# A change to a kernel

A Trainium2 kernel in raw Bass. Each change is traced through the code before it is run; then its result is given, and at the end why.

## The inputs

The reference program's inputs, by name, type and shape:

~~~text
x: float32 [3125, 48]
src: int32 [103125]
dst: int32 [103125]
edge_attr_40: float32 [103125, 40]
edge_weight: float32 [103125]
node_type_119: int32 [3125]
node_vec: float32 [3125]
L1_gnn_W1: float32 [48, 40]
L1_gnn_b1: float32 [48]
L1_gnn_W2: float32 [48, 48]
L1_gnn_b2: float32 [48]
L1_gnn_emb: float32 [119, 32]
L1_gnn_adaptW: float32 [32, 32]
L1_gnn_gamma: float32 [48]
L1_gnn_beta: float32 [48]
~~~

## The kernel

This version passes the check below. Parts that the changes do not touch are left out, as marked.

~~~python
import numpy as np
import concourse.bass as bass
import concourse.mybir as mybir
from contextlib import ExitStack
F32 = mybir.dt.float32
F16 = mybir.dt.float16
BF16 = mybir.dt.bfloat16
F8 = mybir.dt.float8e4
I32 = mybir.dt.int32
ALU = mybir.AluOpType
ACT = mybir.ActivationFunctionType
AX = mybir.AxisListType
NODES, EDGES, FEAT, RBF, TYPES, EMB = 3125, 103125, 48, 40, 119, 32
L = 125
NB = NODES // L
LANES = 128
BATCH = 5
RING = 3
TURNS = 54
CHUNKS = BATCH * RING * TURNS
SLACK = CHUNKS * LANES - EDGES
BE = BATCH * LANES
HALF = -(-BATCH // 2)
# ... lines 24 to 29 stand in the diff
DUMP = CHUNKS - EDGES // LANES
GROUP = 4
GROUPS = BLOCK // GROUP
ALL = NB * GROUPS
PAIRS = BLOCK // 2
PAIR_G = GROUP // 2
CAP = OWN * LANES
# ... lines 37 to 54 left out
REC = FEAT + 3
KEYW = 2 + (GROUP - 1) * REC
OCTETS = -(-ALL // 2)
TW = FEAT + 1 + EMB
GW = TW + EMB
AW = FEAT + 1
HOTW = 3 * GROUP * LANES // 2
MAGIC = 12582912.0
# ... lines 63 to 69 left out
def batches_before(it, k, back):
    at = k - back
# ... lines 72 to 78 left out
def wait(engine, semaphore, count):
    if not (isinstance(count, int) and count <= 0):
        engine.wait_ge(semaphore, count)
def build(nc, src_col, dst_col, src_row, dst_row, weight, attr_t, x, node_type, mult,
          w1t, b1, w2t, b2, emb, emb_t, adapt_t, gamma, beta, out):
    ctx = ExitStack()
    with ctx:
# ... lines 86 to 99 left out
        iota_l = sb("iota_l", [128, LANES], BF16)
        iota_g = sb("iota_g", [128, LANES, GROUP], BF16)
        iota_nb = sb("iota_nb", [128, NB], BF16)
        lane = sb("lane", [128, 1])
        earlier = sb("earlier", [LANES, LANES], BF16)
# ... lines 105 to 111 left out
        w1t_sb = sb("w1t_sb", [SET2 + RBF, SET2 + FEAT])
# ... lines 113 to 119 left out
        keys_or_work = sb("keys_or_work", [LANES, 2 * NB * TW])
# ... lines 121 to 127 left out
        hot = keys_or_work[:, 0:TURN_G * GROUP * LANES].bitcast(BF16).rearrange("p (u a l s) -> p u a l s", u=TURN_G, a=2, s=GROUP)
# ... lines 129 to 132 left out
        edge_f = edges_or_nodes[:, 0:4 * CHUNKS].rearrange("p (i t) -> p i t", i=4)
        kspan = edges_or_nodes[:, 0:2 * turn_words].rearrange("p (u q c) -> p u q c", u=2, c=KEYW)
        hot_words = TURN_G * GROUP * LANES
        assert hot_words + RING * adj_words <= 2 * NB * TW
        adj_s = keys_or_work[:, hot_words:hot_words + RING * adj_words].bitcast(BF16).rearrange("p (k q l) -> p k q l", k=RING, l=LANES)
# ... lines 138 to 143 stand in the diff
        msg = meta_or_parts[:, 0:3 * 2 * GROUP * AW].rearrange("p (u s f) -> p u s f", u=3, s=2 * GROUP)
        room_or_got = sb("room_or_got", [128, CHUNKS * 4])
        room = room_or_got[:, :].rearrange("p (t i) -> p t i", i=4)
        y3 = room_or_got[0:L, 0:NB * FEAT * 3 // 2].bitcast(BF16)
        y3b = y3.rearrange("p (b j f) -> p b j f", j=3, f=FEAT)
        y_low = room_or_got[0:L, NB * FEAT * 3 // 2:NB * FEAT * 5 // 2].rearrange("p (b f) -> p b f", f=FEAT)
        got_at = [0]
        def got_room(words):
            at = got_at[0]
# ... lines 153 to 159 left out
        blk16 = sb("blk16", [LANES, 2, CHUNKS + 2 * BATCH], BF16)
# ... lines 161 to 171 left out
        attr_r = sb("attr_r", [SET2 + RBF, RING, WIDE])
        brow_r = sb("brow_r", [LANES, RING, BE], F16)
        srow_r = sb("srow_r", [NB, RING, BE], F16)
        hid_r = sb("hid_r", [SET2 + FEAT + 1, RING, WIDE])
        rec_r = sb("rec_r", [LANES, 2 * RING, BATCH, REC])
        room_r = sb("room_r", [LANES, RING, BATCH, 4])
        seen_r = sb("seen_r", [NB, RING, BATCH, 2, 2, NB], BF16)
        srct_r = sb("srct_r", [NB, RING, BE], BF16)
        slane_r = sb("slane_r", [LANES, RING, BATCH, LANES], BF16)
        same = sb("same", [LANES, BATCH, LANES], BF16)
        kcur = sb("kcur", [LANES, 2, 2, TURN_G * GROUP], BF16)
        adcw = sb("adcw", [LANES, 2, 2, 2 * GROUP])
        ahead_r = sb("ahead_r", [LANES, RING, BATCH])
        pick = sb("pick", [LANES, BATCH, 2, NB])
        found = sb("found", [LANES, BATCH, 2])
        over_acc = sb("over_acc", [L, AW])
        calc = sb("calc", [LANES, 7, BATCH])
# ... lines 189 to 192 left out
        pos_r = sb("pos_r", [LANES, 2 * RING, BATCH], I32)
# ... lines 194 to 205 left out
        src_by = both[:, 0:half].rearrange("p (b t) -> p b t", b=NB)
        dst_by = both[:, half:2 * half].rearrange("p (b t) -> p b t", b=NB)
        used = [0]
        def carve(rows, words, dt=F32):
            at = used[0]
# ... lines 211 to 215 left out
        blocks_r = carve(LANES, 2 * RING * 2 * BATCH * NB // 2, BF16).rearrange("p (u a c b) -> p u a c b", u=2 * RING, a=2, c=BATCH)
# ... lines 217 to 237 left out
        def bank(b, rows, cols, at=0):
            return banks[0:rows, 512 * b + at:512 * b + at + cols]
        hid_ps = bank(0, SET2 + FEAT, WIDE)
        gate_ps = bank(1, LANES, HALF * 2 * FEAT).rearrange("p (j i f) -> p j i f", j=HALF, i=2)
        seen_ps = bank(2, NB, BATCH * NB).rearrange("p (c b) -> p c b", b=NB)
        found_ps = bank(3, LANES, BATCH * 2 * NB).rearrange("p (c k b) -> p c k b", k=2, b=NB)
# ... lines 244 to 252 left out
            return bank(b, LANES, 3 * width).rearrange("p (j f) -> p j f", j=3)
        names = """keys_in rows_in weight_in small_in gemb_in nodes_in const_made blank_made pads_made
            rows_made row_step rows_stored pairs_done folded_made ranked room_put seen_low over_halved embw_done
            embtab_made embtab_stored emb_gathered blocks_made blocks_put total_done rowtot_made rowpre_done over_made
# ... lines 257 to 263 stand in the diff
            """.split()
        S = {name: sem(name) for name in names}
        blanked = [sem(f"blanked{u}") for u in range(BLANKS_FIRST)]
        batch_in = [sem(f"batch_in{k}") for k in range(RING)]
        stored = [sem(f"stored{r}") for r in range(2 * RING)]
# ... lines 269 to 286 left out
        def all_stored(engine):
            for r in range(2 * RING):
                engine.wait_ge(stored[r], 16 * BATCH * TURNS // 2)
# ... lines 290 to 297 left out
        def overflowing(engine):
            engine.wait_ge(S["many_made"], 2)
            return engine.If(engine.value_load(many_i[0:1, 0:1], min_val=0, max_val=OVER) > 0)
        def over_slots(engine, layer, body, finish=None):
# ... lines 302 to 330 left out
        def adcw_ps(m):
            at = 512 * (4 + m % 2 * 2) + GROUP * GW + 4
# ... lines 333 to 347 left out
        def _(sp):
# ... lines 349 to 424 left out
            def load_col(j, slot, use):
                last = (GROUPS * (j + 1) - 1) // 2
# ... lines 427 to 441 left out
            def load_over(layer):
                def load(o, n):
# ... lines 444 to 446 left out
                    sp.dma_start(o_offs[0:1, :], over_dram[bass.ds(o, 1), :]).then_inc(S["over_in"], 16)
# ... lines 448 to 457 left out
            sp.wait_ge(S["col_done"], 2 * NB)
            all_landed(sp, wide_stored)
            def load_group(n):
                u = n % BUFS
                q, j = place_of(n)
                at = j * GROUPS + q
                wait(sp, S["part_used"], n // 2 - BUFS // 2 + 1)
                sp.dma_start(ones_pair[:, u, :], ones_dram[:, at * HOTW:(at + 1) * HOTW]).then_inc(recs_in[u // 2], 16)
                sp.dma_start(rec_s[:, u, :, :].rearrange("p s c -> p (s c)"), by_group_of[:, at, :]).then_inc(recs_in[u // 2], 16)
# ... lines 467 to 473 left out
        def _(pool):
# ... lines 475 to 492 left out
            row_f = [keys_or_work[:, (2 + i) * CHUNKS:(3 + i) * CHUNKS] for i in range(2)]
            def row_step(ins):
                ins.then_inc(S["row_step"], 1)
                row_steps.append(ins)
                pool.wait_ge(S["row_step"], len(row_steps))
            pool.wait_ge(S["rows_in"], 32)
            for i in range(2):
                row_step(nc.gpsimd.tensor_copy(row_f[i], krow_i[:, i, :]))
                row_step(nc.gpsimd.tensor_scalar(row_f[i], row_f[i], -float(L // 2), 1.0 / L, ALU.add, ALU.mult))
                row_step(nc.gpsimd.tensor_scalar(row_f[i], row_f[i], MAGIC, MAGIC, ALU.add, ALU.subtract))
# ... lines 503 to 508 stand in the diff
                    rows = min(BLOCK // 2, OVER - q * (BLOCK // 2))
                    at = q * (BLOCK // 2) * LANES
                    pool.dma_start(records[at:at + rows * LANES, :].rearrange("(p r) c -> p r c", p=LANES),
                                   blank[:, 0:rows, :]).then_inc(S["over_blank"], 16)
                pool.dma_start(ends_dram.rearrange("(s d) -> s d", d=NB), ends_sb[:, :]).then_inc(S["ends_stored"], 16)
                pool.wait_ge(S["ends_stored"], 16)
                pool.dma_start(ends_b, ends_dram.rearrange("(a e) -> a e", a=1).to_broadcast([L, NB * NB])).then_inc(S["ends_in"], 16)
# ... lines 516 to 519 left out
            def store_batch(it, k, odd, times):
# ... lines 521 to 528 left out
                pool.wait_ge(S["pos_made"], m + 1)
                pool.wait_ge(S["meta_put"], m + 1)
                pool.nop(nofuse=True)
                for c in range(BATCH):
                    pool.indirect_dma_start(reach, bass.IndirectOffsetOnAxis(ap=pos_r[:, r, c:c + 1], axis=0),
                                            rec_r[:, r, c, :], None).then_inc(stored[r], 16)
# ... lines 535 to 537 left out
            for b in range(NB):
                pool.indirect_dma_start(nemb[:, b, :], None, emb_dram,
                                        bass.IndirectOffsetOnAxis(ap=type_sb[:, b:b + 1], axis=0)).then_inc(S["emb_gathered"], 16)
            def multiply(m):
                u = m % 2
                wait(pool, S["added"], m - 1)
# ... lines 544 to 547 left out
            def split_last(m):
                u, of = m % PARTS, len(octet(m)) * GROUP
                pool.wait_ge(S["mid_made"], m + 1)
                nc.gpsimd.tensor_tensor(part[:, u, 0:of, 2, :], rest[:, m % 2, 0:of, :], part[:, u, 0:of, 1, :], ALU.subtract).then_inc(S["part_made"], 1)
# ... lines 552 to 557 left out
            def split_over(o, n):
# ... lines 559 to 563 left out
                nc.gpsimd.tensor_tensor(rest[:, 0, 0, :], o_msg, hi, ALU.subtract).then_inc(done, 1)
# ... lines 565 to 568 left out
                nc.gpsimd.tensor_tensor(lo, rest[:, 0, 0, :], mid, ALU.subtract).then_inc(S["over_part"], 1)
# ... lines 570 to 572 left out
        def _(act):
            act.wait_ge(S["blank_made"], 2)
            rows = BLOCK // 2 * LANES
            def put_blanks(j):
                wait(act, blanked[j % BLANKS_FIRST], 32 * (j // BLANKS_FIRST))
                for b in (2 * j, 2 * j + 1):
                    act.dma_start(records[OVER * LANES + b * rows:OVER * LANES + (b + 1) * rows, :].rearrange("(p r) c -> p r c", p=LANES),
                                  blank[:, :, :]).then_inc(blanked[j % BLANKS_FIRST], 16)
# ... lines 581 to 587 stand in the diff
            def shadow(it, k):
                n, of = groups_of(it, k)
                act.wait_ge(S["hot_made"], n + of)
                wait(act, wide_stored[k], 16 * (it - LAG))
                act.nop(nofuse=True)
                nc.scalar.activation(wide_s[:, k, 0:of, 0:GROUP * LANES].rearrange("p u (s l) -> p u s l", s=GROUP),
                                     hot[:, 2 * k:2 * k + of, 0, :, :].rearrange("p u l s -> p u s l"), ACT.Copy, saturate=False).then_inc(S["hot_copied"], 1)
                act.wait_ge(S["adj_done"], n + of)
                wait(act, adj_stored[k], 16 * (it - LAG))
                nc.scalar.activation(adj_s[:, k, 0:of * PAIR_G, :], counts_ps[:, 0:of * PAIR_G, :], ACT.Copy).then_inc(S["adj_copied"], 1)
                for p in range(of):
                    act.wait_ge(S["turn_done"], n + p + 1)
                    act.nop(nofuse=True)
                    nc.scalar.activation(wide_s[:, k, p, GROUP * LANES:], turned_ps(p), ACT.Copy, saturate=False).then_inc(S["turn_copied"], 1)
            def sort_step(it, k, odd, times):
                m = it * RING + k
                act.wait_ge(S["seen_done"], m + 1)
                nc.scalar.activation(seen_r[:, k, :, 0, 0, :], seen_ps, ACT.Copy).then_inc(S["seen_put"], 1)
                if isinstance(it, int) and BLANKS_FIRST + m < NB:
                    put_blanks(BLANKS_FIRST + m)
                if k or not isinstance(it, int) or it:
                    put_gates(*batch_before(it, k, odd, times))
                act.wait_ge(S["hid_done"], m + 1)
                nc.scalar.activation(hid_r[0:SET2 + FEAT, k, :], hid_ps, ACT.Silu, bias=b1_sb[:, :]).then_inc(S["silu_done"], 1)
                of = shadowed(it, k, 1)
                if of:
                    shadow(*of)
            def put_gates(it, k, odd, times):
                m, r = it * RING + k, odd * RING + k
                act.wait_ge(S["gate_done"], m + 1)
                wait(act, stored[r], 16 * BATCH * times)
                act.wait_ge(S["meta_put"], m + 1)
                for c in range(BATCH):
                    nc.scalar.activation(rec_r[:, r, c, 0:FEAT], gate_ps[:, c % HALF, c // HALF, :], ACT.Copy,
                                         scale=rec_r[:, r, c, FEAT:FEAT + 1]).then_inc(S["gate_put"], 1)
            turns(act, sort_step)
            put_gates(TURNS - 1, RING - 1, 1, TURNS // 2 - 1)
            def root():
                nonlocal_count[0] += 1
                act.wait_ge(S["root_arg"], nonlocal_count[0])
                nc.scalar.activation(n1[:, 1, :], n1[:, 0, :], ACT.Sqrt).then_inc(S["root_done"], 1)
# ... lines 629 to 632 left out
            for layer in range(2):
                def copy_over(o, n):
                    act.wait_ge(S["over_counts"], n + 1)
                    nc.scalar.activation(o_adj, bank(over_banks(layer)[0], LANES, LANES), ACT.Copy).then_inc(S["over_adj"], 1)
                def over_added(layer):
                    act.wait_ge(S["over_used"], 1 + (layer + 1) * OVER)
                act.wait_ge(S["col_done"], NB * (layer + 1))
                over_slots(act, layer, copy_over, over_added)
                for first, at, of in (LAST_SUMS if layer else [(SUMS[0][g], 5 * g, 1) for g in PIECES]):
                    if layer:
                        act.wait_ge(S["parts_made"], 6)
                    nc.scalar.activation(y_low[:, at:at + 5 * of, :].rearrange("p (k r) f -> p k r f", k=of), sums_in(first, of)[1], ACT.Copy).then_inc(S["low_put"], 1)
            root()
            def copy_got(m):
                u = m % 2
                wait(act, S["prod_made"], 2 * (m - 1))
                for i, n in enumerate(octet(m)):
                    act.wait_ge(S["got_done"], n + 1)
                    nc.scalar.activation(got[:, u, GROUP * i:GROUP * i + GROUP, :], got_ps(m)[:, i, :, AW:GW], ACT.Copy).then_inc(S["got_copied"], 1)
            def make_hi(m):
                of = len(octet(m)) * GROUP
                act.wait_ge(S["msg_made"], m + 1)
                wait(act, S["part_used"], m - PARTS + 1)
                nc.scalar.activation(part[:, m % PARTS, 0:of, 0, :], msg_of(m), ACT.Copy).then_inc(S["hi_made"], 1)
            def make_mid(m):
                of = len(octet(m)) * GROUP
                act.wait_ge(S["rest_made"], m + 1)
                nc.scalar.activation(part[:, m % PARTS, 0:of, 1, :], rest[:, m % 2, 0:of, :], ACT.Copy).then_inc(S["mid_made"], 1)
# ... lines 661 to 667 left out
            def copy_over(o, n):
                act.wait_ge(S["over_turn"], o + 1)
                nc.scalar.activation(o_hot_t, bank(5, LANES, LANES).bitcast(BF16).rearrange("p (a l) -> p a l", a=2),
                                     ACT.Copy).then_inc(S["over_turned"], 1)
                act.wait_ge(S["over_got"], o + 1)
                nc.scalar.activation(o_got, bank(6, LANES, GW), ACT.Copy).then_inc(S["over_got_copied"], 1)
            over_slots(act, 2, copy_over)
            root()
            root()
        @block.tensor
        def _(pe):
            pe.wait_ge(S["small_in"], 16 * 11)
            nc.tensor.matmul(embw_ps, embt_sb[:, :], adapt_sb[:, :], start=True, stop=True).then_inc(S["embw_done"], 1)
# ... lines 681 to 689 stand in the diff
            last.then_inc(S["pairs_done"], 1)
            pe.wait_ge(S["late_made"], 1)
            nc.tensor.matmul(late_ps, ones_l[:, :], late_p[:, :], start=True, stop=True).then_inc(S["late_done"], 1)
            pe.wait_ge(S["folded_made"], 1)
            nc.tensor.matmul(total_ps, fold[:, :], folded[:, :], start=True, stop=True).then_inc(S["total_done"], 1)
# ... lines 695 to 700 stand in the diff
                m = it * RING + k
                r = odd * RING + k
                def count(c, lo, hi):
                    return nc.tensor.matmul(seen_ps[:, lo:hi, :], blocks_r[:, r, 0, c, :],
                                            blocks_r[:, r, 1, c:c + 1, :].to_broadcast([LANES, hi - lo, NB]),
                                            start=False, stop=False, skip_group_check=True)
                pe.wait_ge(S["blocks_put"], m + 1)
                pe.nop(nofuse=True)
                for c in range(BATCH - 1):
                    last = count(c, c + 1, BATCH)
# ... lines 711 to 720 stand in the diff
                pe.wait_ge(S["seen_low"], m + 1)
                pe.wait_ge(S["srct_made"], m + 1)
                wait(pe, S["found_read"], m)
                for c in range(BATCH):
                    for part_of in range(2):
                        last = nc.tensor.matmul(found_ps[:, c, :, :], srct_r[:, k, c * LANES:(c + 1) * LANES], seen_r[:, k, c, part_of, :, :],
                                                start=(part_of == 0), stop=(part_of == 1), skip_group_check=True)
                last.then_inc(S["found_done"], 1)
                for c in range(BATCH):
                    count(c, 0, c + 1)
                if k or not isinstance(it, int) or it:
                    degrees(m - 1, (k - 1) % RING, (r - 1) % (2 * RING))
            def gates(m, k):
                pe.wait_ge(S["silu_done"], m + 1)
                wait(pe, S["gate_put"], BATCH * m)
                for j in range(HALF):
                    last = nc.tensor.matmul(gate_ps[:, j, :, :], hid_r[:, k, j * LANES:(j + 1) * LANES], w2b_sb[:, :],
                                            start=True, stop=True, skip_group_check=True)
                last.then_inc(S["gate_done"], 1)
            def degrees(m, k, r):
                pe.wait_ge(S["slane_made"], m + 1)
                for c in range(BATCH):
                    last = nc.tensor.matmul(deg_ps, slane_r[:, k, c, :], blocks_r[:, r, 0, c, :],
                                            start=False, stop=False, skip_group_check=True)
                last.then_inc(S["deg_done"], 1)
            def shadow(it, k):
                n, of = groups_of(it, k)
                pe.wait_ge(S["hot_made"], n + of)
                wait(pe, S["adj_copied"], batch_of(it, k))
                for p in range(of):
                    for t in range(GROUP):
                        last = nc.tensor.matmul(counts_ps[:, PAIR_G * p + t // 2, :], hot[:, 2 * k + p, 1, :, t // 2 + t % 2 * 2], hot[:, 2 * k + p, 0, :, t // 2 + t % 2 * 2],
                                                start=(t % 2 == 0), stop=(t % 2 == 1), skip_group_check=True)
                    last.then_inc(S["adj_done"], 1)
                wait(pe, S["turn_copied"], n)
                for p in range(of):
                    turned = turned_ps(p).rearrange("p (a s l) -> p a s l", a=2, s=GROUP)
                    for a in range(2):
                        for t in range(GROUP):
                            last = nc.tensor.transpose(turned[:, a, t, :], hot[:, 2 * k + p, a, :, t], ident[:, :])
                    last.then_inc(S["turn_done"], 1)
# ... lines 762 to 774 left out
            def column(layer, i):
# ... lines 776 to 783 left out
                for q in range(PAIRS):
# ... lines 785 to 788 left out
                    last = nc.tensor.matmul(sums[:, FEAT:2 * FEAT], col_r[0:L, slot, q, :], y3[:, j * 3 * FEAT + 2 * FEAT:(j + 1) * 3 * FEAT],
# ... lines 790 to 803 left out
            for layer in range(2):
# ... lines 805 to 815 left out
                def over_step(o, n):
# ... lines 817 to 821 left out
                    y_at, _, _ = over_offsets()
# ... lines 823 to 828 left out
            def gather(m):
                wait(pe, S["msg_made"], m - 1)
                pe.wait_ge(recs_in[m % (BUFS // 2)], 64 * (m // (BUFS // 2)) + 32 * len(octet(m)))
                for i, n in enumerate(octet(m)):
                    u = n % BUFS
                    q, j = place_of(n)
                    for t in range(GROUP):
# ... lines 836 to 839 left out
                        for p in range(3):
                            last = nc.tensor.matmul(got_ps(m)[:, i, t, TW:GW], hot_t[0:L, u, 0, t, :], s3[:, p, b * EMB:(b + 1) * EMB],
                                                    start=(p == 0), stop=(p == 2), skip_group_check=True)
                    last.then_inc(S["got_done"], 1)
            def scatter(m):
# ... lines 845 to 849 left out
                for i, n in enumerate(octet(m)):
# ... lines 851 to 855 left out
                    for t in range(GROUP):
                        mine = part[:, v, GROUP * i + t, :, :]
                        if q == GROUPS - 1 and t % 2:
                            for p in range(3):
                                last = nc.tensor.matmul(extra_ps(j), hot_s[:, u, t, :], mine[:, p, :], start=False, stop=False, skip_group_check=True)
                        else:
                            last = nc.tensor.matmul(couple_ps(q)[:, t % 2, :, :], hot_s[:, u, t, :], mine, start=False, stop=False, skip_group_check=True)
                    if j == NB - 1 and i == 0 and len(octet(m)) == 2:
                        last.then_inc(S["couple_done"], 1)
                last.then_inc(S["part_used"], 1)
# ... lines 866 to 873 left out
            def over_step(o, n):
                pe.wait_ge(S["over_hot"], n + 1)
                turned = bank(5, LANES, LANES).bitcast(BF16).rearrange("p (a l) -> p a l", a=2)
                for a in range(2):
                    last = nc.tensor.transpose(turned[:, a, :], o_hot[:, a, :], ident[:, :])
                last.then_inc(S["over_turn"], 1)
                _, t_at, s_at = over_offsets()
# ... lines 881 to 884 left out
                for j in range(3):
                    last = nc.tensor.matmul(bank(6, LANES, EMB, TW), o_hot_t[0:L, 0, :], s3[:, j, bass.ds(s_at, EMB)],
                                            start=(j == 0), stop=(j == 2), skip_group_check=True)
                last.then_inc(S["over_got"], 1)
# ... lines 889 to 893 left out
        def _(dve):
            steps = [0]
            def link(ins):
                steps[0] += 1
                ins.then_inc(S["step"], 1)
                dve.wait_ge(S["step"], steps[0])
            osteps = [0]
            def olink(ins):
                osteps[0] += 1
                ins.then_inc(S["ostep"], 1)
                dve.wait_ge(S["ostep"], osteps[0])
# ... lines 905 to 909 left out
            V.memset(blank[:, :, FEAT + 1:REC], -1.0).then_inc(S["blank_made"], 1)
            V.memset(hid_r[:, :, :], 1.0).then_inc(S["ones_made"], 1)
            def block_of(out, in_i, key_f, work):
                link(V.tensor_copy(key_f, in_i))
                link(V.tensor_scalar(work, key_f, -float(L // 2), 1.0 / L, ALU.add, ALU.mult))
                link(V.tensor_scalar(out, work, MAGIC, MAGIC, ALU.add, ALU.subtract))
            f = [edge_f[:, i, :] for i in range(4)]
            dve.wait_ge(S["keys_in"], 32)
# ... lines 918 to 926 stand in the diff
            link(V.tensor_tensor(f[1], f[0], f[0], ALU.mult))
            link(V.tensor_scalar(f[0], f[1], REACH * REACH, None, ALU.is_ge))
            V.tensor_reduce(late_p[:, :], f[0], AX.X, ALU.max).then_inc(S["late_made"], 1)
            eye = ident[0:L, 0:L].rearrange("p (b t) -> p b t", t=BATCH)
            V.tensor_reduce(group_of[:, :], eye.rearrange("p b t -> p t b"), AX.X, ALU.add)
            link(V.tensor_reduce(fold[:, :], eye, AX.X, ALU.add))
            link(V.tensor_scalar(f[0], f[0], -1.0, 1.0, ALU.mult, ALU.add))
            for i in range(2):
                V.scalar_tensor_tensor(meta[:, :, 1 + i], blk16[:, i, 0:CHUNKS], -float(L), f[2 + i], ALU.mult, ALU.add).then_inc(S["meta_made"], 1)
            dve.wait_ge(S["meta_made"], 2)
            link(V.tensor_tensor(f[3], sblk, dblk, ALU.is_equal))
            link(V.tensor_scalar(f[1], f[3], float(CAP), float(CAP), ALU.mult, ALU.add))
            link(V.tensor_tensor(room[:, :, 3], f[1], f[0], ALU.mult))
            link(V.scalar_tensor_tensor(room[:, :, 0], sblk, float(NB), dblk, ALU.mult, ALU.add))
            link(V.tensor_scalar(f[1], sblk, float(GROUPS), float(1 - GROUPS * GROUP * LANES), ALU.is_ge, ALU.mult))
            link(V.scalar_tensor_tensor(f[1], sblk, float(GROUP * LANES), f[1], ALU.mult, ALU.add))
            link(V.tensor_scalar(f[2], f[1], float(OVER * LANES), None, ALU.add))
            link(V.scalar_tensor_tensor(room[:, :, 1], dblk, float(BLOCK * LANES), f[2], ALU.mult, ALU.add))
            link(V.tensor_scalar(f[2], f[2], -1.0, float(OVER * LANES + (GROUPS - 1) * GROUP * LANES + 1 - 2 * CAP), ALU.mult, ALU.add))
            link(V.tensor_tensor(room[:, :, 2], f[2], f[3], ALU.mult))
            dve.wait_ge(S["embw_done"], 1)
# ... lines 948 to 964 stand in the diff
            V.tensor_reduce(folded[:, :], counted[:, :, :].rearrange("p c b -> p b c"), AX.X, ALU.add).then_inc(S["folded_made"], 1)
            dve.wait_ge(S["total_done"], 1)
            edges_n, room_n, slots_n, run_n = [count_sb[:, i, :] for i in range(4)]
            link(V.tensor_copy(edges_n, total_ps))
            dve.wait_ge(S["late_done"], 1)
            link(V.tensor_scalar(late_no[:, :], late_ps, 0.5, None, ALU.is_lt))
            link(V.tensor_scalar(room_n, diag_cap[:, :], float(CAP), late_no[:, 0:1], ALU.add, ALU.mult))
            link(V.tensor_tensor(slots_n, edges_n, room_n, ALU.subtract))
            link(V.tensor_scalar(slots_n, slots_n, (LANES - 1) / 2.0, 1.0 / LANES, ALU.add, ALU.mult))
            link(V.tensor_scalar(slots_n, slots_n, MAGIC, MAGIC, ALU.add, ALU.subtract))
# ... lines 975 to 981 left out
            V.tensor_tensor(over_sb[:, :], over_sb[:, :], room_n, ALU.subtract).then_inc(S["over_made"], 1)
# ... lines 983 to 986 left out
            V.tensor_tensor(over_at[1], over_all, over_at[0], ALU.subtract).then_inc(S["over_halved"], 1)
            V.tensor_scalar(ends_sb[:, :], run_n, rowpre_ps, None, ALU.add).then_inc(S["many_made"], 1)
            V.tensor_copy(many_i[:, :], many_ps).then_inc(S["many_made"], 1)
            with overflowing(dve):
                dve.wait_ge(S["ends_in"], 16)
# ... lines 992 to 995 left out
                olink(V.tensor_scalar(srcb, numb, -float(NB // 2), 1.0 / NB, ALU.add, ALU.mult))
                olink(V.tensor_scalar(srcb, srcb, MAGIC, MAGIC, ALU.add, ALU.subtract))
                olink(V.scalar_tensor_tensor(dstb, srcb, -float(NB), numb, ALU.mult, ALU.add))
                g32, at0 = otab[:, 4, :], otab[:, 5, :]
                olink(V.tensor_scalar(work, srcb, -2.0, 0.2, ALU.add, ALU.mult))
                olink(V.tensor_scalar(work, work, MAGIC, MAGIC, ALU.add, ALU.subtract))
                olink(V.tensor_scalar(g32, work, 32.0, None, ALU.mult))
                olink(V.scalar_tensor_tensor(at0, srcb, 2.0 * FEAT, g32, ALU.mult, ALU.add))
                olink(V.tensor_scalar(work, work, 2.5, 5.0 * 512, ALU.is_lt, ALU.mult))
                olink(V.tensor_tensor(work, work, at0, ALU.add))
# ... lines 1006 to 1078 stand in the diff
                wait(dve, S["hot_made"], TURN_G * (it - LAG - 1))
                for a in range(2):
                    V.tensor_copy(kcur[:, odd, a, 0:GROUP * groups].rearrange("p (g s) -> p g s", s=GROUP), kspan[:, odd, 0:groups, a:a + (GROUP - 1) * REC + 1:REC]).then_inc(S["kcur_made"], 1)
                dve.wait_ge(S["kcur_made"], 2 * (it - LAG + 1))
            def make_hots(it, k, odd, times):
                if k == 0:
                    take_keys(it, odd, times)
                n, of = groups_of(it, k)
                wait(dve, S["adj_done"], n - TURN_G + 2)
                wait(dve, S["turn_done"], n - TURN_G + 2)
                wait(dve, S["hot_copied"], batch_of(it, k) - RING + 1)
                for p in range(of):
                    g = 2 * k + p
                    keys = kcur[:, odd, :, GROUP * g:GROUP * g + GROUP].rearrange("p a (o s) -> p a o s", o=1)
                    V.tensor_tensor(hot[:, g, :, :, :], iota_g[:, :, :].rearrange("p (o l) s -> p o l s", o=1).to_broadcast([LANES, 2, LANES, GROUP]),
                                    keys.to_broadcast([LANES, 2, LANES, GROUP]), ALU.is_equal).then_inc(S["hot_made"], 1)
            def put_blocks(m, r):
                V.tensor_tensor(blocks_r[:, r, :, :, :], blk16[:, :, bass.ds(m * BATCH, BATCH)].rearrange("p a (c o) -> p a c o", o=1).to_broadcast([LANES, 2, BATCH, NB]),
                                iota_nb[:, :].rearrange("p (a c b) -> p a c b", a=1, c=1).to_broadcast([LANES, 2, BATCH, NB]), ALU.is_equal).then_inc(S["blocks_put"], 1)
            dve.wait_ge(S["rows_stored"], 32)
# ... lines 1099 to 1105 stand in the diff
                put_blocks(it * RING + k + 2, (odd * RING + k + 2) % (2 * RING))
            turns(dve, batch_step)
            sort_step(TURNS, 0, TURNS % 2, TURNS // 2, front=False)
            for it, k in TAIL[:1]:
                make_hots(it, k, it % 2, it // 2)
            dve.wait_ge(S["deg_done"], TURNS * RING)
            dve.wait_ge(S["nodes_in"], 48)
            def nb(ap, width=FEAT):
                return ap.rearrange("p (b a) -> p b a", a=1).to_broadcast([L, NB, width])
            link(V.tensor_scalar(n1[:, 2, :], deg_ps[0:L], 0.0, None, ALU.is_gt))
            V.tensor_scalar(n1[:, 0, :], deg_ps[0:L], 1.0, None, ALU.max).then_inc(S["root_arg"], 1)
            for it, k in TAIL[1:2]:
                make_hots(it, k, it % 2, it // 2)
            dve.wait_ge(S["root_done"], 1)
# ... lines 1120 to 1124 left out
            def split_y():
# ... lines 1126 to 1128 left out
                V.tensor_tensor(y3b[:, :, 2, :], y_low, y3b[:, :, 1, :], ALU.subtract).then_inc(S["parts_made"], 1)
# ... lines 1130 to 1133 left out
            def over_into(n, width, space, which, most, b):
                at = dve.value_load(o_offs[0:1, which:which + 1], min_val=0, max_val=most)
                dve.wait_ge(S["over_summed"], n + 1)
                V.tensor_reduce(over_acc[:, 0:width], over_sums(width, b)[0:L].rearrange("p j f -> p f j"), AX.X, ALU.add).then_inc(S["acc_step"], 1)
# ... lines 1138 to 1145 left out
            def over_hot(o, n):
                dve.wait_ge(S["over_in"], 32 * n + 32)
                for a in range(2):
                    last = V.tensor_scalar(o_hot[:, a, :], iota_l[:, :], o_rec[:, FEAT + 1 + a:FEAT + 2 + a], None, ALU.is_equal)
                last.then_inc(S["over_hot"], 1)
            def over_done(layer):
                dve.wait_ge(S["over_used"], 1 + (layer + 1) * OVER)
            dve.wait_ge(S["col_done"], NB)
            dve.wait_ge(S["hot_copied"], BATCHES)
            link(V.tensor_tensor(n1[:, 2, :], dinv[:, :], dinv[:, :], ALU.mult))
            over_slots(dve, 0, count_over(0), over_done)
            def read_piece(g):
                hi, low = sums_in(SUMS[0][g], 1)
                mine = t_a[:, 5 * g:5 * g + 5, :]
                dve.wait_ge(S["low_put"], PIECES.index(g) + 1)
                V.tensor_tensor(mine.rearrange("p (k r) f -> p k r f", k=1), hi, y_low[:, 5 * g:5 * g + 5, :].rearrange("p (k r) f -> p k r f", k=1), ALU.add).then_inc(S["piece_read"], 1)
            def split_piece(g):
                mine, scale = t_a[:, 5 * g:5 * g + 5, :], n1[:, 2, 5 * g:5 * g + 5]
# ... lines 1164 to 1169 left out
                V.tensor_tensor(parts[2], low, parts[1], ALU.subtract).then_inc(S["parts_made"], 1)
# ... lines 1171 to 1202 left out
                V.tensor_scalar(n1[:, 0, :], n1[:, 2, :], 1.0 / FEAT, LN_EPS, ALU.mult, ALU.add).then_inc(S["root_arg"], 1)
# ... lines 1204 to 1219 left out
            V.tensor_tensor(t3b[:, 2, :, 0:FEAT], tc3, t3b[:, 1, :, 0:FEAT], ALU.subtract).then_inc(S["parts_made"], 1)
# ... lines 1221 to 1330 left out
~~~

## The check

Each version is built for the chip and then run in the instruction-level simulator with its race detector on. The run must end, and the outputs must be finite and agree with the reference within bounds. A version can fail by a data race, a semaphore race, a deadlock, NaN or inf, wrong values, a read of memory that it has not written, or a refusal by the build. The simulator fills memory that was never written with NaN and refuses most reads of bytes that still belong to an earlier tile.

## Change 1, to the kernel above

~~~diff
--- before.py
+++ after.py
@@ -24,6 +24,7 @@
 SET2 = 64
 WIDE = HALF * LANES
 STRIDE = CHUNKS // BATCH
+FIRST_G = 80
 OWN = 2
 BLOCK = OWN * NB + 2
 SLOTS = NB * BLOCK
@@ -138,6 +139,7 @@
         wide_s, wide_pair = [edges_or_nodes[:, 2 * turn_words:2 * turn_words + RING * wide_words].bitcast(dt).rearrange("p (k u c) -> p k u c", k=RING, u=2) for dt in (F8, BF16)]
         h_sb = edges_or_nodes[0:L, 0:NB * FEAT].rearrange("p (b f) -> p b f", f=FEAT)
         t3 = edges_or_nodes[0:L, NB * FEAT:NB * FEAT + (3 * NB * TW + 1) // 2].bitcast(BF16)[:, 0:3 * NB * TW].rearrange("p (j f) -> p j f", j=3)
+        cut_f = [keys_or_work[:, i * CHUNKS:(i + 1) * CHUNKS] for i in range(4)]
         w_sb = sb("w_sb", [LANES, CHUNKS])
         meta_or_parts = sb("meta_or_parts", [128, CHUNKS * 3])
         meta = meta_or_parts[:, :].rearrange("p (t i) -> p t i", i=3)
@@ -257,7 +259,7 @@
             cut_arg cut_done meta_made ones_made hid_done silu_done gate_done gate_put seen_done seen_put
             found_done found_read srct_made slane_made deg_done pos_made meta_put kcur_made hi_made mid_made
             couple_done couple_read rest_made prod_made added over_summed acc_step step late_made late_done
-            ostep dstep root_arg root_done parts_made hot_made adj_done piece_read low_put pre_in adj_copied hot_copied turn_done turn_copied col_done many_made ends_in
+            ostep dstep root_arg root_done parts_made hot_made adj_done cut_abs piece_read low_put pre_in adj_copied hot_copied turn_done turn_copied col_done many_made ends_in
             ends_stored otab_made otab_stored over_blank over_in over_hot over_counts over_adj over_used
             over_turn over_turned over_got over_got_copied over_ad over_msg over_split over_part msg_made
             gated_made adcw_made tot_made got_done got_copied part_made part_used out_made out_stored
@@ -503,6 +505,13 @@
             row_step(nc.gpsimd.tensor_copy(row16[:, 1, :], row_f[0]))
             row_step(nc.gpsimd.tensor_scalar(row_f[0], row_f[0], float(NB), None, ALU.mult))
             nc.gpsimd.tensor_tensor(row16[:, 0, :], row_f[0], row_f[1], ALU.add).then_inc(S["rows_made"], 1)
+            pool.wait_ge(S["rows_made"], 1)
+            pool.wait_ge(S["blocks_made"], 2)
+            pool.wait_ge(S["weight_in"], 16)
+            row_step(nc.gpsimd.tensor_scalar(cut_f[0], w_sb[:, :], 1.0 / 12.0, None, ALU.mult))
+            row_step(nc.gpsimd.tensor_scalar(cut_f[1], cut_f[0], MAGIC, MAGIC, ALU.add, ALU.subtract))
+            row_step(nc.gpsimd.tensor_tensor(cut_f[2], cut_f[0], cut_f[1], ALU.subtract))
+            nc.gpsimd.tensor_scalar(cut_f[3], cut_f[2], 0.5, -0.5, ALU.min, ALU.max).then_inc(S["cut_arg"], 1)
             with overflowing(pool):
                 pieces = -(-OVER * 2 // BLOCK)
                 for q in range(pieces):
@@ -581,7 +590,11 @@
             for j in range(BLANKS_FIRST):
                 put_blanks(j)
             act.wait_ge(S["cut_arg"], 1)
-            nc.scalar.activation(edge_f[:, 1, :], edge_f[:, 0, :], ACT.Sin).then_inc(S["cut_done"], 1)
+            nc.scalar.activation(cut_f[2], cut_f[3], ACT.Abs).then_inc(S["cut_abs"], 1)
+            act.wait_ge(S["cut_abs"], 1)
+            nc.scalar.activation(cut_f[0], cut_f[2], ACT.Copy, scale=-2.0 * float(np.pi), bias=float(np.pi) / 2).then_inc(S["cut_abs"], 1)
+            act.wait_ge(S["cut_abs"], 2)
+            nc.scalar.activation(cut_f[1], cut_f[0], ACT.Sin).then_inc(S["cut_done"], 1)
             act.wait_ge(S["ones_made"], 1)
             act.wait_ge(S["small_in"], 16 * 11)
             act.wait_ge(S["meta_made"], 3)
@@ -681,9 +694,11 @@
             pe.wait_ge(S["const_made"], 17)
             for ps in (pair_ps, seen_ps.rearrange("p c b -> p (c b)"), deg_ps):
                 nc.tensor.matmul(ps, none[:, 0:ps.shape[0]], none[:, 0:ps.shape[1]], start=True, stop=False, skip_group_check=True)
-            pe.wait_ge(S["blocks_made"], 2)
+            pe.wait_ge(S["blocks_made"], 1)
             src_flat, dst_flat = [which.rearrange("p b t -> p (b t)") for which in (src_by, dst_by)]
             for g in range(STRIDE):
+                if g == FIRST_G:
+                    pe.wait_ge(S["blocks_made"], 2)
                 every = slice(g, CHUNKS * NB, STRIDE)
                 last = nc.tensor.matmul(pair_ps, src_flat[:, every], dst_flat[:, every],
                                         start=False, stop=False, skip_group_check=True)
@@ -695,6 +710,8 @@
             pe.wait_ge(S["rowtot_made"], 1)
             nc.tensor.matmul(rowpre_ps, before_nb[:, :], count_sb[:, 3, NB - 1:NB], start=True, stop=True).then_inc(S["rowpre_done"], 1)
             nc.tensor.matmul(many_ps, count_sb[:, 3, NB - 1:NB], ones_nb[:, 0:1], start=True, stop=True).then_inc(S["rowpre_done"], 1)
+            pe.wait_ge(batch_in[0], 64)
+            nc.tensor.matmul(hid_ps, w1t_sb[:, :], attr_r[:, 0, :], start=True, stop=True).then_inc(S["hid_done"], 1)
             pe.wait_ge(S["over_halved"], 1)
             pe.wait_ge(S["many_made"], 2)
             def sort_step(it, k, odd, times):
@@ -711,10 +728,11 @@
                 last.then_inc(S["seen_done"], 1)
                 if k or not isinstance(it, int) or it:
                     gates(m - 1, (k - 1) % RING)
-                pe.wait_ge(batch_in[k], 64 * it + 64)
-                wait(pe, S["silu_done"], m)
-                pe.nop(nofuse=True)
-                nc.tensor.matmul(hid_ps, w1t_sb[:, :], attr_r[:, k, :], start=True, stop=True).then_inc(S["hid_done"], 1)
+                if not isinstance(m, int) or m:
+                    pe.wait_ge(batch_in[k], 64 * it + 64)
+                    wait(pe, S["silu_done"], m)
+                    pe.nop(nofuse=True)
+                    nc.tensor.matmul(hid_ps, w1t_sb[:, :], attr_r[:, k, :], start=True, stop=True).then_inc(S["hid_done"], 1)
                 of = shadowed(it, k, 1)
                 if of:
                     shadow(*of)
@@ -918,9 +936,11 @@
             dve.wait_ge(S["const_made"], 17)
             for i in range(2):
                 block_of(blk16[:, i, 0:CHUNKS], key_i[:, i, :], f[2 + i], f[i])
-            for a, which in enumerate((src_by, dst_by)):
-                for b in range(NB):
-                    last = V.tensor_scalar(which[:, b, :], blk16[:, a, 0:CHUNKS], float(b), None, ALU.is_equal)
+            for cut in (slice(0, FIRST_G), slice(FIRST_G, STRIDE)):
+                for a, which in enumerate((src_by, dst_by)):
+                    for b in range(NB):
+                        last = V.tensor_scalar(which[:, b, :].rearrange("p (t g) -> p t g", g=STRIDE)[:, :, cut],
+                                               blk16[:, a, 0:CHUNKS].rearrange("p (t g) -> p t g", g=STRIDE)[:, :, cut], float(b), None, ALU.is_equal)
                 last.then_inc(S["blocks_made"], 1)
             sblk, dblk = blk16[:, 0, 0:CHUNKS], blk16[:, 1, 0:CHUNKS]
             link(V.scalar_tensor_tensor(f[0], dblk, -LATE_STEP, chunk_no[:, :], ALU.mult, ALU.add))
@@ -948,17 +968,79 @@
             dve.wait_ge(S["small_in"], 16 * 11)
             V.tensor_copy(embtab[:, EMB:2 * EMB], embw_ps).then_inc(S["embtab_made"], 1)
             dve.wait_ge(S["weight_in"], 16)
-            link(V.tensor_scalar(f[0], w_sb[:, :], 1.0 / 12.0, None, ALU.mult))
-            link(V.tensor_scalar(f[1], f[0], MAGIC, MAGIC, ALU.add, ALU.subtract))
-            link(V.tensor_tensor(f[2], f[0], f[1], ALU.subtract))
-            link(V.tensor_scalar(f[3], f[2], -1.0, 0.5, ALU.mult, ALU.min))
-            link(V.scalar_tensor_tensor(f[1], f[2], 0.5, f[3], ALU.min, ALU.max))
-            V.tensor_scalar(f[0], f[1], -2.0 * float(np.pi), float(np.pi) / 2, ALU.mult, ALU.add).then_inc(S["cut_arg"], 1)
             dve.wait_ge(S["cut_done"], 1)
-            link(V.tensor_scalar(f[2], f[1], 0.5, 0.5, ALU.mult, ALU.add))
+            link(V.tensor_scalar(f[2], cut_f[1], 0.5, 0.5, ALU.mult, ALU.add))
             link(V.tensor_scalar(f[3], w_sb[:, :], 6.0, None, ALU.is_lt))
             V.tensor_tensor(meta[:, :, 0], f[2], f[3], ALU.mult).then_inc(S["meta_made"], 1)
             dve.wait_ge(S["meta_made"], 3)
+            def sort_step(it, k, odd, times, front=True, back=True, seen=True):
+                m = it * RING + k
+                b = (k - 1) % RING
+                r = odd * RING + k
+                r_back = odd * RING + k - 1 if k else (1 - odd) * RING + RING - 1
+                chunk = m * BATCH
+                _, rank, over, beyond, first, extra, at = [calc[:, i, :] for i in range(7)]
+                def second(ins):
+                    ins.then_inc(S["dstep"], 1)
+                def after(count):
+                    dve.wait_ge(S["dstep"], (m - 1) * CHAIN + count)
+                def lanes_and_rank(c):
+                    if front:
+                        ins = V.tensor_scalar(slane_r[:, k, c, :], iota_l[:, :], rec_r[:, r, c, FEAT + 1:FEAT + 2], None, ALU.is_equal)
+                        if c == BATCH - 1:
+                            ins.then_inc(S["slane_made"], 1)
+                        V.scalar_tensor_tensor(same[:, c, :], brow_r[:, k, c * LANES:(c + 1) * LANES], room_r[:, k, c, 0:1], earlier[:, :],
+                                               ALU.is_equal, ALU.mult, accum_out=ahead_r[:, k, c:c + 1]).then_inc(S["ranked"], 1)
+                if front:
+                    wait(dve, stored[r], 16 * BATCH * times)
+                    V.tensor_copy(rec_r[:, r, :, FEAT:REC], meta[:, bass.ds(chunk, BATCH), :]).then_inc(S["meta_put"], 1)
+                    V.tensor_copy(room_r[:, k, :, :], room[:, bass.ds(chunk, BATCH), :]).then_inc(S["room_put"], 1)
+                    dve.wait_ge(batch_in[k], 64 * it + 64)
+                    wait(dve, S["found_done"], m - RING + 1)
+                    V.tensor_scalar(srct_r[:, k, :], srow_r[:, k, :], lane[0:NB, 0:1], None, ALU.is_equal).then_inc(S["srct_made"], 1)
+                    wait(dve, S["deg_done"], m - RING + 1)
+                    dve.wait_ge(S["meta_put"], m + 1)
+                    dve.wait_ge(S["room_put"], m + 1)
+                wait(dve, S["ranked"], m * BATCH)
+                if back:
+                    dve.wait_ge(S["found_done"], m)
+                    V.tensor_tensor(pick[:, :, :, :], found_ps,
+                                    blocks_r[:, (odd * RING + k - 1) % (2 * RING), 1, :, :].rearrange("p c (a b) -> p c a b", a=1).to_broadcast([LANES, BATCH, 2, NB]),
+                                    ALU.mult).then_inc(S["found_read"], 1)
+                lanes_and_rank(0)
+                if back:
+                    dve.wait_ge(S["found_read"], m)
+                    second(V.tensor_reduce(found[:, :, :], pick[:, :, :, :], AX.X, ALU.add))
+                lanes_and_rank(1)
+                if seen and (front or not back):
+                    dve.wait_ge(S["seen_put"], m + 1)
+                    V.tensor_tensor(seen_r[:, k, :, 1, 0, :], seen_ps, seen_r[:, k, :, 0, 0, :], ALU.subtract).then_inc(S["seen_low"], 1)
+                if back:
+                    after(1)
+                    second(V.tensor_tensor(rank, ahead_r[:, b, :], found[:, :, 0], ALU.add))
+                lanes_and_rank(2)
+                if back:
+                    after(2)
+                    second(V.scalar_tensor_tensor(extra, rank, float(CAP), room_r[:, b, :, 2], ALU.is_ge, ALU.mult))
+                    second(V.tensor_tensor(beyond, rank, room_r[:, b, :, 3], ALU.is_ge))
+                    after(3)
+                    second(V.tensor_tensor(first, extra, room_r[:, b, :, 1], ALU.add))
+                lanes_and_rank(3)
+                if back:
+                    after(5)
+                    second(V.scalar_tensor_tensor(extra, rank, 2.0, first, ALU.mult, ALU.add))
+                    second(V.tensor_tensor(over, found[:, :, 1], rank, ALU.add))
+                    after(7)
+                    second(V.tensor_tensor(at, over, extra, ALU.subtract))
+                lanes_and_rank(4)
+                if back:
+                    after(8)
+                    second(V.tensor_tensor(over, at, beyond, ALU.mult))
+                    after(9)
+                    V.tensor_tensor(pos_r[:, r_back, :], extra, over, ALU.add).then_inc(S["pos_made"], 1)
+                    dve.wait_ge(S["pos_made"], m)
+            CHAIN = 9
+            sort_step(0, 0, 0, 0, back=False, seen=False)
             dve.wait_ge(S["pairs_done"], 1)
             link(V.tensor_tensor(counted[:, :, :], pair_ps.rearrange("p (b t) -> p t b", t=BATCH),
                                  group_of[:, :].rearrange("p (c a) -> p c a", a=1).to_broadcast([L, BATCH, NB]), ALU.mult))
@@ -1006,73 +1088,6 @@
                 for i, (which, width) in enumerate(((dstb, 3 * FEAT), (dstb, TW), (srcb, EMB), (srcb, AW), (at0, 1), (work, 1))):
                     last = V.tensor_scalar(otab_i[:, :, i], which, float(width), None, ALU.mult)
                 last.then_inc(S["otab_made"], 1)
-            def sort_step(it, k, odd, times, front=True, back=True):
-                m = it * RING + k
-                b = (k - 1) % RING
-                r = odd * RING + k
-                r_back = odd * RING + k - 1 if k else (1 - odd) * RING + RING - 1
-                chunk = m * BATCH
-                _, rank, over, beyond, first, extra, at = [calc[:, i, :] for i in range(7)]
-                def second(ins):
-                    ins.then_inc(S["dstep"], 1)
-                def after(count):
-                    dve.wait_ge(S["dstep"], (m - 1) * CHAIN + count)
-                def lanes_and_rank(c):
-                    if front:
-                        ins = V.tensor_scalar(slane_r[:, k, c, :], iota_l[:, :], rec_r[:, r, c, FEAT + 1:FEAT + 2], None, ALU.is_equal)
-                        if c == BATCH - 1:
-                            ins.then_inc(S["slane_made"], 1)
-                        V.scalar_tensor_tensor(same[:, c, :], brow_r[:, k, c * LANES:(c + 1) * LANES], room_r[:, k, c, 0:1], earlier[:, :],
-                                               ALU.is_equal, ALU.mult, accum_out=ahead_r[:, k, c:c + 1]).then_inc(S["ranked"], 1)
-                if front:
-                    wait(dve, stored[r], 16 * BATCH * times)
-                    V.tensor_copy(rec_r[:, r, :, FEAT:REC], meta[:, bass.ds(chunk, BATCH), :]).then_inc(S["meta_put"], 1)
-                    V.tensor_copy(room_r[:, k, :, :], room[:, bass.ds(chunk, BATCH), :]).then_inc(S["room_put"], 1)
-                    dve.wait_ge(batch_in[k], 64 * it + 64)
-                    wait(dve, S["found_done"], m - RING + 1)
-                    V.tensor_scalar(srct_r[:, k, :], srow_r[:, k, :], lane[0:NB, 0:1], None, ALU.is_equal).then_inc(S["srct_made"], 1)
-                    wait(dve, S["deg_done"], m - RING + 1)
-                    dve.wait_ge(S["meta_put"], m + 1)
-                    dve.wait_ge(S["room_put"], m + 1)
-                wait(dve, S["ranked"], m * BATCH)
-                if back:
-                    dve.wait_ge(S["found_done"], m)
-                    V.tensor_tensor(pick[:, :, :, :], found_ps,
-                                    blocks_r[:, (odd * RING + k - 1) % (2 * RING), 1, :, :].rearrange("p c (a b) -> p c a b", a=1).to_broadcast([LANES, BATCH, 2, NB]),
-                                    ALU.mult).then_inc(S["found_read"], 1)
-                lanes_and_rank(0)
-                if back:
-                    dve.wait_ge(S["found_read"], m)
-                    second(V.tensor_reduce(found[:, :, :], pick[:, :, :, :], AX.X, ALU.add))
-                lanes_and_rank(1)
-                if front:
-                    dve.wait_ge(S["seen_put"], m + 1)
-                    V.tensor_tensor(seen_r[:, k, :, 1, 0, :], seen_ps, seen_r[:, k, :, 0, 0, :], ALU.subtract).then_inc(S["seen_low"], 1)
-                if back:
-                    after(1)
-                    second(V.tensor_tensor(rank, ahead_r[:, b, :], found[:, :, 0], ALU.add))
-                lanes_and_rank(2)
-                if back:
-                    after(2)
-                    second(V.scalar_tensor_tensor(extra, rank, float(CAP), room_r[:, b, :, 2], ALU.is_ge, ALU.mult))
-                    second(V.tensor_tensor(beyond, rank, room_r[:, b, :, 3], ALU.is_ge))
-                    after(3)
-                    second(V.tensor_tensor(first, extra, room_r[:, b, :, 1], ALU.add))
-                lanes_and_rank(3)
-                if back:
-                    after(5)
-                    second(V.scalar_tensor_tensor(extra, rank, 2.0, first, ALU.mult, ALU.add))
-                    second(V.tensor_tensor(over, found[:, :, 1], rank, ALU.add))
-                    after(7)
-                    second(V.tensor_tensor(at, over, extra, ALU.subtract))
-                lanes_and_rank(4)
-                if back:
-                    after(8)
-                    second(V.tensor_tensor(over, at, beyond, ALU.mult))
-                    after(9)
-                    V.tensor_tensor(pos_r[:, r_back, :], extra, over, ALU.add).then_inc(S["pos_made"], 1)
-                    dve.wait_ge(S["pos_made"], m)
-            CHAIN = 9
             def take_keys(it, odd, times):
                 groups = min(TURN_G, ALL - (it - LAG) * TURN_G) if isinstance(it, int) else TURN_G
                 dve.wait_ge(kspan_in[odd], 16 * (times - LAG // 2 + 1))
@@ -1099,7 +1114,10 @@
             for m in range(2):
                 put_blocks(m, m)
             def batch_step(it, k, odd, times):
-                sort_step(it, k, odd, times, back=not (isinstance(it, int) and it == k == 0))
+                begun = it * RING + k if isinstance(it, int) else 2
+                sort_step(it, k, odd, times, front=begun > 0, back=begun > 1)
+                if begun == 0:
+                    sort_step(0, 1, 0, 0, front=False)
                 if not (isinstance(it, int) and it < LAG):
                     make_hots(it, k, odd, times)
                 wait(dve, S["deg_done"], it * RING + k - 4)
~~~

### Trace

1. Hunks in order.
- `FIRST_G = 80` is new.
- `cut_f` adds four views of `keys_or_work` at words 0, 810, 1620 and 2430 (CHUNKS = 5*3*54 = 810).
- Semaphore `cut_abs` is new.
- Pool gains four instructions on `cut_f`; the last increments `cut_arg`.
- ACT runs Abs, Copy and Sin on `cut_f`.
- PE waits `blocks_made` 1, then 2 at g = 80.
- PE's first `hid_ps` matmul (bank 0) moves ahead of the `over_halved` and `many_made` waits and is skipped at m = 0.
- DVE makes the block masks in two cuts.
- DVE loses six cutoff instructions. `sort_step` moves up, gains `seen`, and runs its front for batch 0 before the `pairs_done` wait.
- `batch_step` splits batches 0 and 1.

2. Do the two mask cuts cover what PE reads? STRIDE = 810//5 = 162. PE reads `slice(g, CHUNKS * NB, STRIDE)` over flat index b*810 + t. Since 810 = 5*162, index mod 162 equals t mod 162. DVE's `"p (t g) -> p t g"` with g=162 cuts on that same residue: 0..79, then 80..161. `last.then_inc` sits inside `for cut`, so `blocks_made` reaches 1 only after both `src_by` and `dst_by` have their first cut. VectorE's queue is strict FIFO, and the increment is on the cut's final instruction. At g = 79 PE needs residue 79 (first cut); at g = 80 it waits for 2. The 125 columns per matmul are unchanged.

3. What lies under `cut_f`? The end is word 3240, inside 2*25*81 = 4050. `row_f` sits at 1620..3240, so `cut_f[2]` and `cut_f[3]` overlay it. The last use of `row_f` is the instruction that increments `rows_made`, and pool waits `rows_made` 1 first. DVE's reads of `key_i` are linked in `block_of` before any mask, so `blocks_made` 2 covers them wherever `key_i` lies. The placements of `key_i`, `krow_i` and `row16` are left out. `krow_i` is read only by row steps that are already waited on. A store still reading `row16` would matter if it lay below 3240; no printed line says that it does.

4. The pool chain. `cut_f[0]`, `[1]` and `[2]` each go through `row_step`, which waits for its own completion. The last writes `cut_f[3]` from `cut_f[2]`. All operands are SBUF with immediate scalars. `w_sb` is covered by `weight_in` 16. The numbering `len(row_steps)` continues the same list, so each wait has its exact count.

5. The ACT chain. After `cut_arg` 1, pool has finished with all four slices. Abs reads `cut_f[3]` and writes `cut_f[2]`, which pool last read in the `cut_arg` instruction itself. Copy waits `cut_abs` 1, and Sin waits `cut_abs` 2. Values: with r the clamped remainder, pi/2 - 2*pi*|r| lies in [-pi/2, pi/2], as before, because the old max of min(r, 0.5) and min(-r, 0.5) was also |r|. The Trainium skill gives ACTIVATE as func(scale*in + bias), and lists abs and copy as fillers of every table set. No step here leaves Sin's previous range.

6. DVE after the removed block. `weight_in` and `cut_done` waits remain. DVE reads `cut_f[1]` after `cut_done`. It writes f[2] and f[3], whose last readers (the `room[:, :, 2]` step) were linked. The old f[1] is no longer needed. `meta_made` reaches 3 as before and ACT waits on it after Sin, so no cycle forms between ACT and DVE.

7. Early `sort_step(0, 0, 0, 0, back=False, seen=False)`. It runs before `pairs_done`, while PE may still read `src_by` and `dst_by`. Does it write memory carved with them? It writes `rec_r`, `room_r`, `srct_r`, `slane_r`, `same` and `ahead_r`, all separate `sb` tensors. On DVE the carved `blocks_r` is touched only by `put_blocks` and the back part, both later. `meta` is complete through `meta_made` 3, and `room` through links. Constants follow `const_made` 17. `brow_r` and `srow_r` follow `batch_in[0]` 64. Counts left: `meta_put` 1, `room_put` 1, `srct_made` 1, `slane_made` 1, `ranked` 5.

8. Can that wait on `batch_in[0]` hang? Rows are finished by pool at `rows_made`, before its new waits. Pool's next wait, `blocks_made` 2, comes from DVE before any `batch_in` wait. SP's issue order is left out. A load placed behind something made after `pairs_done` would lock DVE, but nothing printed puts it there.

9. First trips of `batch_step`.
- begun = 0: `front=False, back=False` gives only the `seen` part, since `front or not back` is true: wait `seen_put` 1, then `seen_low` 1. Then `sort_step(0, 1, 0, 0, front=False)` has m = 1 and back only: `ranked` 5 is met. `found_done` 1 needs PE's `blocks_put` 1, `seen_low` 1 and `srct_made` 1, all given. `blocks_r` index is 0, `r_back` is 0, `dstep` ends at 9, `pos_made` is 1. The `seen` part is off because back is true.
- begun = 1: front only, m = 1. `ranked` 5 is met, `seen_put` 2, `seen_low` 2.
- begun = 2: front and back; `found_done` 2, `after(1)` waits 9 + 1 = 10. The chain does 9 steps, so the counts agree.
- Symbolic trips have begun = 2, as before. The closing `sort_step(TURNS, ...)` uses `front=False` with back true, so it skips `seen` as before.
No batch is ranked or positioned twice.

10. Does PE block DVE at begun = 0? For m = 0 PE does counts, skips hid, waits `seen_low` 1, then finds. `gates` belongs to m = 1. ACT takes `seen_put` before `hid_done`. PE's m = 1 `blocks_put` 2 is already supplied by the two `put_blocks` calls. The chain moves.

11. The early hid matmul. `w1t_sb` follows PE's `small_in` 16*11; `attr_r[:, 0]` follows `batch_in[0]` 64. `hid_done` still counts one per batch: 1 here, none at m = 0, since the guard is `not isinstance(m, int) or m`. It passes the `many_made` wait, after which DVE has read `rowpre_ps` and `many_ps`. It uses `start=True` in bank 0, columns 0..383, four quadrants. Their banks are left out, so whether they meet bank 0 cannot be read; no printed line places a live tensor there. The pad rows of `attr_r` also have unseen writers, but the matmul still follows `rowtot_made` and the load semaphore.

12. Weighing. No printed line yields a fault. Counts, slices and aliases close. The riskiest new access is pool's and ACT's use of `cut_f` over `row_f` and the keys, closed by `pool.wait_ge(S["rows_made"], 1)` and `pool.wait_ge(S["blocks_made"], 2)`. Residual risk is bank 0's neighbours (a data race) and SP's load order (a hang). The forecast is a pass.

Verdict before the run: it passes the check (chance of passing: 75 in 100).

### Result

The version failed with a data race.

~~~text
RaceCondition: Single-core race (core 0)
WRITE(rec_r) without proper synchronization with prior op READ(rec_r) that updates rows_stored to 16, but this WRITE only waited on rows_stored >= 0. The prior op is SDMA packets on HWDGE queue of SP (qSPDynamicHW) engines 0,1,2,3,4,5,6,7,8,9,10,11,12,13,14,15 (#22 on engine 0).
Prior Instruction I-77 :  SP DMACopy wait:S[rows_made]>=1 out=[dt.float16@bucket_dram_set:[[810, 128], [1, 810]]] in=[dt.float16@rec_r_set:[[3060, 128], [1, 810]]] queue=qSPDynamicHW mode=Copy oob_is_err=True cce_op=AluOpType.bypass single_packet=False ant_dge_precooked=True  update:S[rows_stored]+=16
Current Instruction I-22215 : DVE TensorCopy wait:S[meta_made]>=3 out=[dt.float32@rec_r_set+48:[[1530, 128], [51, 5], [1, 3]]] in=[dt.float32@meta_or_parts_set:[[2430, 128], [1, 15]]]  update:S[meta_put]++1
~~~

## Trying a fix

The current instruction writes `rec_r` at word 48, five records 51 words apart, three words each: the `meta_put` copy of batch 0. The prior one is SP's store of 810 fp16 values, words 0 to 404 of the same `rec_r`, likely through the left-out `row16` view. The writes end at word 254, so all five overlap. DVE has only `meta_made` 3. The kernel's wait for `rows_stored` 32 stands above the first `put_blocks` and used to precede every `sort_step`; the early `sort_step(0, 0, 0, 0, back=False, seen=False)` now runs before it. The wait on `batch_in[0]` comes after the write. The repair must order this write after the stores. Waiting for 32, not 16, is needed because two stores share the count. No other early call of `sort_step` is printed.

~~~diff
--- before.py
+++ after.py
@@ -1041,4 +1041,5 @@
                     dve.wait_ge(S["pos_made"], m)
             CHAIN = 9
+            dve.wait_ge(S["rows_stored"], 32)
             sort_step(0, 0, 0, 0, back=False, seen=False)
             dve.wait_ge(S["pairs_done"], 1)
~~~

The wait puts all of batch 0's front after both row stores, and SP starts the printed one at `rows_made` 1, which pool reaches before its new waits. No semaphore count changes; the later wait becomes redundant but harmless. A circle through DVE would need SP to hold the stores behind DVE's later work, which is unlikely. The remaining risk is a second hidden alias, in the other tensors that the early front writes or in PSUM bank 0 under the early hid matmul. Chance of passing: 77 in 100.

The patched version passed the check.

The run confirms that ordering batch 0's front after the row stores removes the race, and that SP's order permits it; the patched version was not run on a chip. "two stores share the count" rests partly on left-out lines: one store is shown, and the other 16 is inferred from the threshold. The line that places `row16` is left out too; that the printed store reads `rec_r` comes from the message, and that it does so through `row16` is inferred. The patch cures the fault. It gives up the overlap of the two copies before the `batch_in` wait with the stores; moving the existing wait up would also do.

## Why change 1 failed

An engine may overwrite a buffer that a DMA reads only once something orders the write after those reads, such as a wait for the DMA's full count; the start of the store does not show that it has finished reading. The Trainium skill's DMA page states that only the full count means all data has landed. Before the change, DVE's program order behind its wait supplied this. A chip could be harmed too: engines and DMA are unsynchronized without a semaphore, so overwritten words could be stored as row data (not run).

The trace in hindsight. Step 7 went wrong. It listed the early call's writes to `rec_r`, `room_r` and others and closed with "all separate `sb` tensors", assuming that a separate allocation carries no earlier use. For earlier users of the written memory it checked only the carved masks, and it never listed the waits that the moved block had passed. The printed DVE code has `dve.wait_ge(S["rows_stored"], 32)` after the new call and ahead of the batch loop. The printed DVE code never reads the stored DRAM rows directly; `brow_r` and `srow_r` come under `batch_in`. So a DVE wait on that store pointed to a source buffer that DVE would soon overwrite.

Step 3 did raise a store still reading `row16`, but tested it only against words 0 to 3240 of `keys_or_work`. Step 12's "Counts, slices and aliases close" was therefore false of the aliases, and its list of residual risks left this store out. The counts in steps 2, 9 and 11 hold on recount. The bank 0 and load-order risks in step 12 were left as possibilities, and the patched version met neither in its run.

To carry over. When a block is moved earlier on an engine, list every wait it now precedes, and for each say which buffer that wait protects; a wait on a DMA store may guard the store's source against overwriting as well as its destination for a later reader, and a semaphore raised when the store may begin does not replace it.
